# A change to a kernel

A Trainium2 kernel in raw Bass. Each change is traced through the code before it is run; then its result is given, and at the end why.

## The inputs

The reference program's inputs, by name, type and shape:

~~~text
x: float32 [8, 512, 256]
ctx_1024: float32 [8, 512, 256]
L0_attn_Wq: float32 [256, 256]
L0_attn_bq: float32 [256]
L0_attn_Wk: float32 [256, 256]
L0_attn_bk: float32 [256]
L0_attn_Wv: float32 [256, 256]
L0_attn_bv: float32 [256]
L0_attn_Wp: float32 [256, 256]
L0_attn_bp: float32 [256]
L0_xattn_W_Q: float32 [16, 256, 64]
L0_xattn_W_K: float32 [16, 256, 64]
L0_xattn_W_V: float32 [16, 256, 64]
L0_xattn_W_O: float32 [16, 64, 256]
L0_xattn_b_Q: float32 [16, 64]
L0_xattn_b_K: float32 [16, 64]
L0_xattn_b_V: float32 [16, 64]
L0_xattn_b_O: float32 [256]
L0_ffn_Wg: float32 [8, 256]
L0_ffn_W1: float32 [8, 512, 256]
L0_ffn_b1: float32 [8, 512]
L0_ffn_W2: float32 [8, 512, 256]
L0_ffn_b2: float32 [8, 512]
L0_ffn_W3: float32 [8, 256, 512]
L0_ffn_b3: float32 [8, 256]
~~~

## The kernel

This version passes the check below. Parts that the changes do not touch are left out, as marked.

~~~python
from contextlib import ExitStack
import numpy as np
import concourse.bass as bass
from concourse import mybir
F32 = mybir.dt.float32
BF16 = mybir.dt.bfloat16
FP8 = mybir.dt.float8e4
U32 = mybir.dt.uint32
I32 = mybir.dt.int32
ALU = mybir.AluOpType
ACT = mybir.ActivationFunctionType
AX_X = mybir.AxisListType.X
P = 128
NB, SEQ, DIM = 8, 512, 256
TOK = NB * SEQ
TT = SEQ // P
DC = DIM // P
LIN_D = 16
HEADS, HD = 16, 64
PAIRS = HEADS // 2
INNER = HEADS * HD
STEPS = PAIRS * TT
NE, FF, TOPK = 8, 512, 2
FC = FF // P
ROWTILES = TOK // P
MOE_TILES = TOK * TOPK // P + NE - 1
LIST_COLS = MOE_TILES + 2
DUMP = TOK * TOPK
EPS = 1e-5
FAR = 1e30
C_IDENT, C_CAUSAL, C_TRI, C_BLOCK, C_IOTA, C_LANE = 0, P, 2 * P, 3 * P, 4 * P, 5 * P
C_COLS = 5 * P + 8
# ... lines 33 to 43 left out
    t[:, C_LANE + 3] = 2 * np.arange(P) + 2
    t[:, C_LANE + 4] = -0.5
    t[:, C_LANE + 5] = -0.5
    t[:, C_LANE + 6] = -0.5
    t[:, C_LANE + 7] = -0.5
    return t
def at(i, per, k):
    return i * per + k
def decoder_kernel(nc, x, xT, cT, Wq, Wk, Wv, Wp, bq, bk, bv, bp, WQ, WK, WV, WO, bQ, bK, bV, bO,
                   WgT, W1T, b1, W2T, b2, W3T, b3, consts, out):
    x2_d = nc.dram_tensor("x2_rows", (TOK, DIM), F32, kind="Internal").ap()
    y_d = nc.dram_tensor("expert_rows", (DUMP + P, DIM), F32, kind="Internal").ap()
    with ExitStack() as ctx:
        def sb(name, shape, dt=F32):
            return ctx.enter_context(nc.sbuf_tensor(name, shape, dt))
        def sem(name):
            return ctx.enter_context(nc.semaphore(name))
        PS = ctx.enter_context(nc.psum_tensor("PS", [P, 8, 512], F32))
        cst = sb("cst", [P, C_COLS])
        ident = cst[:, C_IDENT:C_IDENT + P]
        ident_b = sb("ident_b", [P, P], BF16)
        causal_b = sb("causal_b", [P, P], BF16)
# ... lines 66 to 69 left out
        w1_sb = sb("w1_sb", [P, NE * DC * FF])
        ARENA = 40 * 1024
        arena = sb("arena", [P, ARENA])
        used = [0, 0]
        def view(stage, *shape, dt=F32):
            n = int(np.prod(shape)) * (4 if dt in (F32, U32, I32) else 2 if dt == BF16 else 1) // 4
            a = used[stage]
            used[stage] += n
            assert used[stage] <= ARENA, used
            v = arena[:, a:a + n]
            if dt != F32:
                v = v.bitcast(dt)
            if len(shape) > 1:
                names = "abc"[:len(shape)]
                v = v.rearrange(f"p ({' '.join(names)}) -> p {' '.join(names)}",
                                **dict(zip(names[1:], shape[1:])))
            return v
# ... lines 87 to 102 left out
        x1q_s = view(0, TT, DIM, dt=FP8)
        x1qT_s = view(0, DC, SEQ, dt=BF16)
        stats, mv, rstd = view(0, TT, 8), view(0, TT, 2), view(0, TT)
        QT, KT = view(0, 2, SEQ), view(0, 2, SEQ)
        V_s = view(0, 2, TT, P)
        ZT = view(0, PAIRS, SEQ)
        prob, pnorm = view(0, 2, 2, SEQ), view(0, 2, 2, SEQ)
        smin, ssum, sinv = view(0, 2, 2), view(0, 2, 2), view(0, 2, 2)
        PT = [view(0, TT, SEQ) for _ in range(4)]
        used[0] -= 4 * TT * SEQ
        kv_s = view(0, TT, 2 * DIM)
        ek_s, rk_s = view(0, TT, DIM), view(0, TT, DIM)
        eq_s, rq_s = view(0, DC, SEQ), view(0, DC, SEQ)
        qe_s, qm_s = view(0, DC, SEQ), view(0, DC, SEQ)
        x2T_s = rk_s.rearrange("p a b -> p (a b)").rearrange("p (a b) -> p a b", a=DC)
        stage_w = [prob.rearrange("p a b c -> p (a b c)"), pnorm.rearrange("p a b c -> p (a b c)")]
        w2_sb = view(1, NE * DC * FF)
        w3_sb = view(1, NE * FC * DIM)
        b1_b, b2_b, b3_b = view(1, NE * FF), view(1, NE * FF), view(1, NE * DIM)
        mark = used[1]
        top = view(1, ROWTILES, NE)
        topi = view(1, ROWTILES, NE, dt=U32)
# ... lines 125 to 128 left out
        before = view(1, ROWTILES, NE)
# ... lines 130 to 146 left out
        xgT = sb("xgT", [P, 2, DIM])
# ... lines 148 to 161 left out
        p_xt, p_proj, p_s, p_t, p_z = sem("x1qT_mm"), sem("proj_mm"), sem("score_mm"), sem("probT_mm"), sem("z_mm")
        p_y2, p_x2t, p_lg = sem("attn_out_mm"), sem("x2T_mm"), sem("logit_mm")
        a_q, a_k, a_m, a_xt, a_kq = sem("q_exp_relu"), sem("k_exp_relu"), sem("kTvW_sb"), sem("x1qT_sb"), sem("KQ_sb")
        a_e, a_t, a_x2t = sem("exp_done"), sem("probT0_sb"), sem("x2T_sb")
# ... lines 166 to 168 left out
        d_min, d_inv, d_t, d_v, d_z, d_x2, d_lg = sem("row_min"), sem("row_inv"), sem("probT1_sb"), sem("V_sb"), sem("Z_sb"), sem("x2_rows_sb"), sem("logits_sb")
        g_ca, g_cq, g_res, g_ve, g_rs, g_n, g_res2 = sem("ctx_added"), sem("ctx_rounded"), sem("x_plus_bias"), sem("var_eps"), sem("rstd"), sem("prob_normed"), sem("x1_plus_bias")
# ... lines 171 to 174 left out
        m_xt, m_xs, m_g, m_v, m_ht, m_o = sem("xgT_mm"), sem("xgT_sb"), sem("g_mm"), sem("v_mm"), sem("hT_mm"), sem("o_mm")
        m_gb, m_vb, m_si_, m_h, m_hs, m_yo = sem("g_bias"), sem("v_bias"), sem("silu"), sem("h_sb"), sem("hT_sb"), sem("yo_sb")
        c_mix, c_pre, c_st, c_mv, c_ve, c_rs, c_o = sem("mix_half"), sem("mix_pre"), sem("mix_stats"), sem("mix_mv"), sem("mix_ve"), sem("mix_rstd"), sem("mix_out")
        s_passed = sem("waits_passed")
        def wait_alone(eng, semaphore, value):
            eng.wait_ge(semaphore, value)
            eng.sem_inc(s_passed, 1)
        def tile(u, k):
            return u * 2 + k, u + k // 2, k % 2
        block = ctx.enter_context(nc.Block())
        ds = bass.ds
        N_WRAW = 12
        raw_w = [(w, wt, k, n) for w, wt in ((WQ, wQ), (WK, wK), (WV, wV)) for k in range(DC) for n in range(2)]
        @block.sync
        def _(sp):
            sp.dma_start(cst[:, :], consts).then_inc(s_const, 16)
            def load_batch(i):
                sp.dma_start(xT_s, xT[:, ds(i * SEQ, SEQ)].rearrange("(c p) t -> p c t", p=P)).then_inc(s_xT, 16)
                sp.dma_start(cT_s, cT[:, ds(i * SEQ, SEQ)].rearrange("(c p) t -> p c t", p=P)).then_inc(s_cT, 16)
                sp.dma_start(xr_s, x[ds(i * SEQ, SEQ), :].rearrange("(a p) d -> p a d", p=P)).then_inc(s_xr, 16)
            for w, dst in ((Wq, wq), (Wk, wk), (Wv, wv), (Wp, wp)):
                sp.dma_start(dst, w.rearrange("(c p) n -> p c n", p=P)).then_inc(s_wlin, 16)
            sp.dma_start(bq_c, bq.rearrange("(c p) -> p c", p=P), allow_slow_non_contiguous=True).then_inc(s_wlin, 16)
            sp.dma_start(bkv_b[:, 0:DIM], bk.partition_broadcast(P)).then_inc(s_wlin, 16)
            sp.dma_start(bkv_b[:, DIM:2 * DIM], bv.partition_broadcast(P)).then_inc(s_wlin, 16)
# ... lines 200 to 214 left out
            def store_x2(i):
                sp.wait_ge(d_x2, at(i, TT, TT))
                sp.dma_start(x2_d[ds(i * SEQ, SEQ), :].rearrange("(a p) d -> p a d", p=P), x2_s).then_inc(s_x2out, 16)
# ... lines 218 to 234 left out
            sp.dma_start(b3_b, b3.partition_broadcast(P)).then_inc(s_w23, 16)
            sp.wait_ge(m_out[0], 16 * ((MOE_TILES + 1) // 2))
            sp.wait_ge(m_out[1], 16 * (MOE_TILES // 2))
            def load_mix(i, h):
                sp.dma_start(yy[:, h], y_d[ds(i * SEQ * TOPK, SEQ * TOPK), :]
                             .rearrange("(a p j) d -> p a (j d)", p=P, j=TOPK)).then_inc(c_in[h], 16)
                sp.dma_start(xx[:, h], x2_d[ds(i * SEQ, SEQ), :].rearrange("(a p) d -> p a d", p=P)).then_inc(c_in[h], 16)
            load_mix(0, 0)
            load_mix(1, 1)
            for i in range(NB):
                sp.wait_ge(c_o, TT * (i + 1))
                sp.dma_start(out[i * SEQ:(i + 1) * SEQ, :].rearrange("(a p) d -> p a d", p=P), oo[:, i % 2]).then_inc(s_out[i % 2], 16)
                if i + 2 < NB:
                    load_mix(i + 2, i % 2)
# ... lines 249 to 251 left out
        def _(pe):
            mm = nc.tensor.matmul
            def linear_attention(i):
# ... lines 255 to 287 left out
                last.then_inc(p_xt, 1)
            def proj_k(i, p):
                if p == 0:
                    pe.wait_ge(g_cq, at(i, 1, 1))
                else:
                    pe.wait_ge(d_v, at(i, PAIRS, p))
                for k in range(DC):
                    last = mm(PS[:, 7, :], wK[:, k, p * P:(p + 1) * P], cq_s[:, k, :], start=k == 0, stop=k == DC - 1)
                last.then_inc(p_proj, 1)
            def proj_q(i, p):
                pe.wait_ge(a_kq, at(i, 2 * PAIRS, 2 * p + 1))
                if p == 0:
                    pe.wait_ge(a_xt, at(i, 1, 1))
                for k in range(DC):
                    last = mm(PS[:, 7, :], wQ[:, k, p * P:(p + 1) * P], x1qT_s[:, k, :], start=k == 0, stop=k == DC - 1)
                last.then_inc(p_proj, 1)
            def proj_v(i, p):
                pe.wait_ge(a_kq, at(i, 2 * PAIRS, 2 * p + 2))
                for t in range(TT):
                    for k in range(DC):
                        last = mm(PS[:, 7, t * P:(t + 1) * P], cq_s[:, k, t * P:(t + 1) * P], wV[:, k, p * P:(p + 1) * P],
                                  start=k == 0, stop=k == DC - 1)
                last.then_inc(p_proj, 1)
            def scores(i, s):
                p, t = divmod(s, TT)
                n = (t + 1) * P
                if t == 0:
                    pe.wait_ge(a_kq, at(i, 2 * PAIRS, 2 * p + 2))
                if s >= 2:
                    pe.wait_ge(a_e, at(i, 2 * STEPS, 2 * (s - 1)))
                for e in range(2):
                    bank = 2 * (s % 2) + e
                    mm(PS[:, bank, 0:n], QT[e * HD:(e + 1) * HD, p % 2, t * P:(t + 1) * P], KT[e * HD:(e + 1) * HD, p % 2, 0:n],
                       start=True, stop=False)
                    last = mm(PS[:, bank, n - P:n], ident_b[:, :], causal_b[:, :], start=False, stop=True)
                last.then_inc(p_s, 1)
            def transposes(i, s):
                p, t = divmod(s, TT)
                pe.wait_ge(g_n, at(i, STEPS, s + 1))
                if s >= 1:
                    pe.wait_ge(a_t, at(i, STEPS, s))
                    pe.wait_ge(d_t, at(i, STEPS, s))
                for e in range(2):
                    for j in range(t + 1):
                        last = nc.tensor.transpose(PS[:, 4 + e, j * P:(j + 1) * P], pnorm[:, s % 2, e, j * P:(j + 1) * P], ident)
                last.then_inc(p_t, 1)
            def weighted(i, p):
                pe.wait_ge(a_t, at(i, STEPS, TT * (p + 1)))
                pe.wait_ge(d_t, at(i, STEPS, TT * (p + 1)))
                pe.wait_ge(d_v, at(i, PAIRS, p + 1))
                if p >= 1:
                    pe.wait_ge(d_z, at(i, PAIRS, p))
                for j in range(TT):
                    for e in range(2):
                        last = mm(PS[e * HD:(e + 1) * HD, 6, j * P:SEQ], V_s[:, p % 2, j, e * HD:(e + 1) * HD],
                                  PT[2 * (p % 2) + e][:, j, j * P:SEQ], start=j == 0, stop=j == TT - 1)
                last.then_inc(p_z, 1)
            def attention(i):
                proj_k(i, 0)
                proj_q(i, 0)
                proj_v(i, 0)
                scores(i, 0)
                scores(i, 1)
                for s in range(STEPS):
                    p, t = divmod(s, TT)
                    if s + 2 < STEPS:
                        scores(i, s + 2)
                    transposes(i, s)
                    if p + 1 < PAIRS and t < 3:
                        (proj_k, proj_q, proj_v)[t](i, p + 1)
                    if t == 0 and p >= 1:
                        weighted(i, p - 1)
                weighted(i, PAIRS - 1)
            def attention_output(i):
                pe.wait_ge(d_z, at(i, PAIRS, PAIRS))
                for t in range(TT):
                    for p in range(PAIRS):
                        last = mm(PS[:, t // 2, (t % 2) * DIM:(t % 2 + 1) * DIM], ZT[:, p, t * P:(t + 1) * P], wO[:, p, :],
                                  start=p == 0, stop=p == PAIRS - 1)
                    last.then_inc(p_y2, 1)
                pe.wait_ge(d_x2, at(i, TT, TT))
                for k in range(DC):
                    for t in range(TT):
                        last = nc.tensor.transpose(PS[:, 2 + k, t * P:(t + 1) * P], x2_s[:, t, k * P:(k + 1) * P], ident)
                last.then_inc(p_x2t, 1)
                pe.wait_ge(a_x2t, at(i, 1, 1))
                for t in range(TT):
                    for k in range(DC):
                        last = mm(PS[:, 4, t * NE:(t + 1) * NE], x2T_s[:, k, t * P:(t + 1) * P], wg[:, k, :],
                                  start=k == 0, stop=k == DC - 1)
                last.then_inc(p_lg, 1)
                pe.wait_ge(d_lg, at(i, 1, 1))
# ... lines 380 to 389 left out
            mm(PS[:, 0, 0:ROWTILES * NE], tri_b[:, :], both_b, start=True, stop=True)
            mm(PS[:, 1, 0:ROWTILES * NE], ones_b[:, :], both_b, start=True, stop=True).then_inc(r_pre, 1)
            for n in range(ROWTILES * TOPK):
                pe.wait_ge(r_hot, n + 2)
                mm(PS[:, 2, 0:2 * LIST_COLS], lane_hot[:, n % 2, :], code_hot[:, n % 2, :],
                   start=n == 0, stop=n == ROWTILES * TOPK - 1).then_inc(r_list, 1)
            def expert_of(s):
                return pe.value_load(expert[0:1, ds(s, 1)], min_val=0, max_val=NE - 1)
            def tokensT(s, nth, h):
                pe.wait_ge(m_in[h], at(nth, 16, 16))
                for k in range(DC):
                    last = nc.tensor.transpose(PS[:, 0, k * P:(k + 1) * P], xg[:, h, k * P:(k + 1) * P], ident)
                last.then_inc(m_xt, 1)
            def up(s, nth, h):
                e = expert_of(s)
                pe.wait_ge(m_xs, at(s, 1, 1))
                for bank, w, done in ((1 + h, w1_sb, m_g), (3 + h, w2_sb, m_v)):
                    for k in range(DC):
                        last = mm(PS[:, bank, :], xgT[:, h, k * P:(k + 1) * P], w[:, ds(e * (DC * FF) + k * FF, FF)],
                                  start=k == 0, stop=k == DC - 1)
                    last.then_inc(done, 1)
            def down(s, nth, h):
                e = expert_of(s)
                pe.wait_ge(m_h, at(s, 1, 1))
                for f in range(FC):
                    last = nc.tensor.transpose(PS[:, 5, f * P:(f + 1) * P], h_s[:, h, f * P:(f + 1) * P], ident)
                last.then_inc(m_ht, 1)
                pe.wait_ge(m_hs, at(s, 1, 1))
                for f in range(FC):
                    last = mm(PS[:, 6, 0:DIM], hT_s[:, f * P:(f + 1) * P], w3_sb[:, ds(e * (FC * DIM) + f * DIM, DIM)],
                              start=f == 0, stop=f == FC - 1)
                last.then_inc(m_o, 1)
            pe.wait_ge(r_tab, 1)
            pe.wait_ge(s_w1, 16)
            pe.wait_ge(s_w23, 16 * 5)
            tokensT(*tile(0, 0))
            up(*tile(0, 0))
            tokensT(*tile(0, 1))
            with pe.Fori(0, (MOE_TILES - 1) // 2) as u:
                for k in (1, 2):
                    up(*tile(u, k))
                    down(*tile(u, k - 1))
                    tokensT(*tile(u, k + 1))
            pe.wait_ge(m_yo, MOE_TILES - 1)
            down(*tile(0, MOE_TILES - 1))
        @block.scalar
        def _(act):
            A = nc.scalar.activation
            def linear_attention(i):
                for m in range(DC):
                    act.wait_ge(p_q, at(i, DC, m + 1))
                    A(eq_s[:, m, :], PS[:, m, :], ACT.Exp, bias=bq_c[:, m:m + 1])
                    A(rq_s[:, m, :], PS[:, m, :], ACT.Relu, bias=bq_c[:, m:m + 1]).then_inc(a_q, 1)
                for t in range(TT):
                    act.wait_ge(d_kv, at(i, TT, t + 1))
                    A(ek_s[:, t, :], kv_s[:, t, 0:DIM], ACT.Exp)
                    A(rk_s[:, t, :], kv_s[:, t, 0:DIM], ACT.Relu).then_inc(a_k, 1)
                act.wait_ge(p_m, at(i, 1, 1))
                A(m_s.rearrange("p a b -> p (a b)"), PS[:, 7, :], ACT.Copy).then_inc(a_m, 1)
            def proj(i, p, which):
                act.wait_ge(p_proj, at(i, 3 * PAIRS, 3 * p + which + 1))
                if which == 0:
                    A(KT[:, p % 2, :], PS[:, 7, :], ACT.Identity, bias=bK_c[:, p:p + 1]).then_inc(a_kq, 1)
                else:
                    A(QT[:, p % 2, :], PS[:, 7, :], ACT.Identity, bias=nbQ[:, p:p + 1], scale=-1.0 / HD ** 0.5).then_inc(a_kq, 1)
            def exps(i, s):
                n = (s % TT + 1) * P
                act.wait_ge(d_min, at(i, STEPS, s + 1))
                for e in range(2):
                    A(prob[:, s % 2, e, 0:n], PS[:, 2 * (s % 2) + e, 0:n], ACT.Exp, bias=smin[:, s % 2, e:e + 1], scale=-1.0,
                      accum_out=ssum[:, s % 2, e:e + 1]).then_inc(a_e, 1)
            def attention(i):
                proj(i, 0, 0)
                act.wait_ge(p_xt, at(i, 1, 1))
                A(x1qT_s, PS[:, 2:4, :], ACT.Copy).then_inc(a_xt, 1)
                proj(i, 0, 1)
                exps(i, 0)
                exps(i, 1)
                for s in range(STEPS):
                    p, t = divmod(s, TT)
                    act.wait_ge(p_t, at(i, STEPS, s + 1))
                    A(PT[2 * (p % 2)][:, 0:t + 1, t * P:(t + 1) * P],
                      PS[:, 4, 0:(t + 1) * P].rearrange("p (a b) -> p a b", b=P), ACT.Copy).then_inc(a_t, 1)
                    if s + 2 < STEPS:
                        exps(i, s + 2)
                    if p + 1 < PAIRS and t < 2:
                        proj(i, p + 1, t)
                act.wait_ge(p_x2t, at(i, 1, 1))
                A(x2T_s, PS[:, 2:4, :], ACT.Copy).then_inc(a_x2t, 1)
            act.wait_ge(s_wlin, 16 * 8)
            act.wait_ge(s_wo, 16 * 6)
            A(nbQ, bQ_c, ACT.Copy, scale=-1.0 / HD ** 0.5).then_inc(s_cb, 1)
            act.wait_ge(s_cb, 4)
            with act.Fori(0, NB) as i:
                linear_attention(i)
                attention(i)
            act.wait_ge(r_d, 3)
            A(gates[:, 1, :], choice[:, 0, :], ACT.Exp).then_inc(r_e, 1)
            def silu(s, nth, h):
                act.wait_ge(m_gb, at(s, 1, 1))
                A(silu_s[:, h, :], g_s[:, h, :], ACT.Silu).then_inc(m_si_, 1)
            def hidden(s, nth, h):
                act.wait_ge(m_ht, at(s, 1, 1))
                A(hT_s, PS[:, 5, :], ACT.Copy).then_inc(m_hs, 1)
            silu(*tile(0, 0))
            with act.Fori(0, (MOE_TILES - 1) // 2) as u:
                for k in (1, 2):
                    silu(*tile(u, k))
                    hidden(*tile(u, k - 1))
            hidden(*tile(0, MOE_TILES - 1))
        @block.vector
        def _(ve):
            V = nc.vector
            def layer_stats(n0, pre, st, mvt, done_pre, done_st, done_mv):
                for t in range(TT):
                    ve.wait_ge(done_pre, n0 + t + 1)
                    V.bn_stats(st[:, t, 0:6], pre[:, t, :]).then_inc(done_st, 1)
                for t in range(TT):
                    wait_alone(ve, done_st, n0 + t + 1)
                    V.bn_aggr(mvt[:, t, :], st[:, t, 0:6]).then_inc(done_mv, 1)
            def linear_attention(i):
# ... lines 511 to 513 left out
                for t in range(TT):
                    ve.wait_ge(a_k, at(i, TT, t + 1))
                    V.scalar_tensor_tensor(k_s[:, t, :], ek_s[:, t, :], 1.0, rk_s[:, t, :], ALU.min, ALU.add).then_inc(d_kf, 1)
                ve.wait_ge(a_q, at(i, DC, DC))
                V.scalar_tensor_tensor(q_s, eq_s, 1.0, rq_s, ALU.min, ALU.add).then_inc(d_qf, 1)
                ve.wait_ge(p_bd, at(i, 1, 1))
                V.tensor_tensor(bd_s, PS[:, 6, 0:DIM].rearrange("p (a b) -> p a b", b=P),
                                cst[:, C_BLOCK:C_BLOCK + P].unsqueeze(1).to_broadcast([P, DC, P]), ALU.mult).then_inc(d_bd, 1)
                ve.wait_ge(s_cT, at(i, 16, 16))
                V.tensor_scalar(qe_s.bitcast(U32), cT_s.bitcast(U32), 0x7F800000, None, ALU.bitwise_and).then_inc(d_ce, 1)
                ve.wait_ge(d_ce, at(i, 1, 1))
                V.tensor_scalar(qm_s, qe_s, 2.0 ** -6, 1.5 * 2.0 ** 20, ALU.max, ALU.mult).then_inc(d_cm, 1)
                ve.wait_ge(g_res, at(i, 1, 1))
                for t in range(TT):
# ... lines 528 to 532 left out
                for t in range(TT):
                    V.tensor_scalar(x1q_s[:, t, :], pre_s[:, t, :], mv[:, t, 0:1], rstd[:, t:t + 1], ALU.subtract, ALU.mult,
                                    saturate=False).then_inc(d_xq, 1)
                for t in range(TT):
                    V.tensor_scalar(x1_s[:, t, :], pre_s[:, t, :], mv[:, t, 0:1], rstd[:, t:t + 1], ALU.subtract, ALU.mult)\
                     .then_inc(d_x1, 1)
            def proj_v(i, p):
                ve.wait_ge(p_proj, at(i, 3 * PAIRS, 3 * p + 3))
                V.tensor_tensor(V_s[:, p % 2], PS[:, 7, :].rearrange("p (a b) -> p a b", b=P),
                                bV_b[:, p * P:(p + 1) * P].unsqueeze(1).to_broadcast([P, TT, P]), ALU.add).then_inc(d_v, 1)
            def row_min(i, s):
                n = (s % TT + 1) * P
                ve.wait_ge(p_s, at(i, STEPS, s + 1))
                V.tensor_reduce(smin[:, s % 2, :], PS[:, 2 * (s % 2):2 * (s % 2) + 2, 0:n], AX_X, ALU.min).then_inc(d_min, 1)
            def row_inv(i, s):
                ve.wait_ge(a_e, at(i, 2 * STEPS, 2 * s + 2))
                V.reciprocal(sinv[:, s % 2, :], ssum[:, s % 2, :]).then_inc(d_inv, 1)
            def z_rows(i, p):
                ve.wait_ge(p_z, at(i, PAIRS, p + 1))
                V.tensor_copy(ZT[:, p, :], PS[:, 6, :]).then_inc(d_z, 1)
            def attention(i):
                proj_v(i, 0)
                row_min(i, 0)
                row_min(i, 1)
                row_inv(i, 0)
                for s in range(STEPS):
                    p, t = divmod(s, TT)
                    if s + 1 < STEPS:
                        row_inv(i, s + 1)
                    if s + 2 < STEPS:
                        row_min(i, s + 2)
                    ve.wait_ge(p_t, at(i, STEPS, s + 1))
                    V.tensor_copy(PT[2 * (p % 2) + 1][:, 0:t + 1, t * P:(t + 1) * P],
                                  PS[:, 5, 0:(t + 1) * P].rearrange("p (a b) -> p a b", b=P)).then_inc(d_t, 1)
                    if p + 1 < PAIRS and t == 2:
                        proj_v(i, p + 1)
                    if t == 0 and p >= 1:
                        z_rows(i, p - 1)
                z_rows(i, PAIRS - 1)
            def attention_output(i):
                ve.wait_ge(g_res2, at(i, 1, 1))
                for t in range(TT):
                    ve.wait_ge(p_y2, at(i, TT, t // 2 * 2 + 2))
                    V.tensor_tensor(x1_s[:, t, :], PS[:, t // 2, (t % 2) * DIM:(t % 2 + 1) * DIM], res_s[:, t, :],
                                    ALU.add).then_inc(d_pre, 1)
                layer_stats(at(i, 2 * TT, TT), x1_s, stats, mv, d_pre, d_st, d_mv)
                ve.wait_ge(g_rs, at(i, 2, 2))
                wait_alone(ve, s_x2out, at(i, 16, 16))
                for t in range(TT):
                    V.tensor_scalar(x2_s[:, t, :], x1_s[:, t, :], mv[:, t, 0:1], rstd[:, t:t + 1], ALU.subtract, ALU.mult)\
                     .then_inc(d_x2, 1)
                ve.wait_ge(p_lg, at(i, 1, 1))
                V.tensor_copy(logits[:, ds(i * TT, TT), :], PS[:, 4, 0:TT * NE].rearrange("p (a b) -> p a b", b=NE))\
                 .then_inc(d_lg, 1)
            ve.wait_ge(s_const, 16)
            V.tensor_copy(ident_b[:, :], ident)
            V.tensor_copy(causal_b[:, :], cst[:, C_CAUSAL:C_CAUSAL + P]).then_inc(s_cb, 1)
            V.memset(ones_b[:, :], 1.0).then_inc(s_cb, 1)
            V.tensor_copy(tri_b[:, :], cst[:, C_TRI:C_TRI + P]).then_inc(s_cb, 1)
# ... lines 592 to 614 left out
            def done(ins):
                ins.then_inc(r_d, 1)
                step[0] += 1
                ve.wait_ge(r_d, step[0])
# ... lines 619 to 678 left out
            for n in range(ROWTILES * TOPK):
# ... lines 680 to 686 left out
                V.tensor_scalar(code_hot[:, n % 2, LIST_COLS:], cst[:, C_IOTA:C_IOTA + LIST_COLS], tile_f[:, col:col + 1],
                                float(t), ALU.is_equal, ALU.mult).then_inc(r_hot, 1)
            ve.wait_ge(r_list, ROWTILES * TOPK)
            done(V.tensor_copy(hi_s, PS[:, 2, LIST_COLS:2 * LIST_COLS]))
# ... lines 691 to 698 left out
            V.tensor_copy(hi_s, expert_f).then_inc(r_tab, 1)
            def expert_of(s):
                return ve.value_load(expert[0:1, ds(s, 1)], min_val=0, max_val=NE - 1)
            def tokensT(s, nth, h):
                ve.wait_ge(m_xt, at(s, 1, 1))
                V.tensor_copy(xgT[:, h, :], PS[:, 0, 0:DIM]).then_inc(m_xs, 1)
            def gated(s, nth, h):
                e = expert_of(s)
                ve.wait_ge(m_g, at(s, 1, 1))
                V.tensor_tensor(g_s[:, h, :], PS[:, 1 + h, :], b1_b[:, ds(e * FF, FF)], ALU.add).then_inc(m_gb, 1)
                ve.wait_ge(m_v, at(s, 1, 1))
                V.tensor_tensor(v_s[:, h, :], PS[:, 3 + h, :], b2_b[:, ds(e * FF, FF)], ALU.add).then_inc(m_vb, 1)
                ve.wait_ge(m_si_, at(s, 1, 1))
                ve.wait_ge(m_vb, at(s, 1, 1))
                V.tensor_tensor(h_s[:, h, :], silu_s[:, h, :], v_s[:, h, :], ALU.mult).then_inc(m_h, 1)
            def rows_out(s, nth, h, wait=True):
                e = expert_of(s)
                ve.wait_ge(m_o, at(s, 1, 1))
                if wait:
                    ve.wait_ge(m_out[h], nth * 16)
                V.tensor_tensor(yo[:, h, :], PS[:, 6, 0:DIM], b3_b[:, ds(e * DIM, DIM)], ALU.add).then_inc(m_yo, 1)
            ve.wait_ge(s_w23, 16 * 5)
            tokensT(*tile(0, 0))
            gated(*tile(0, 0))
            tokensT(*tile(0, 1))
            for k in (1, 2):
                gated(*tile(0, k))
                rows_out(*tile(0, k - 1), wait=False)
                tokensT(*tile(0, k + 1))
            with ve.Fori(1, (MOE_TILES - 1) // 2) as u:
                for k in (1, 2):
                    gated(*tile(u, k))
                    rows_out(*tile(u, k - 1))
                    tokensT(*tile(u, k + 1))
            rows_out(*tile(0, MOE_TILES - 1))
            for i in range(NB):
                h = i % 2
                ve.wait_ge(c_in[h], 32 * (i // 2 + 1))
                for t in range(TT):
                    V.scalar_tensor_tensor(zz[:, h, t, :], yy[:, h, t, 0:DIM], gates[:, 0, i * TT + t:i * TT + t + 1], xx[:, h, t, :],
                                           ALU.mult, ALU.add).then_inc(c_mix, 1)
                for t in range(TT):
                    ve.wait_ge(c_mix, i * TT + t + 1)
                    V.scalar_tensor_tensor(xx[:, h, t, :], yy[:, h, t, DIM:2 * DIM], gates[:, 1, i * TT + t:i * TT + t + 1],
                                           zz[:, h, t, :], ALU.mult, ALU.add).then_inc(c_pre, 1)
                layer_stats(i * TT, xx[:, h], stats4, mv4, c_pre, c_st, c_mv)
                ve.wait_ge(c_rs, i + 1)
# ... lines 746 to 751 left out
        def _(po):
            G = nc.gpsimd
            half = cst[:, C_LANE + 4:C_LANE + 8]
            def rsqrt(out_, mvt, ve_sem, n, done):
                G.tensor_scalar(out_, mvt[:, :, 1], EPS, 1.0, ALU.add, ALU.mult).then_inc(ve_sem, 1)
                wait_alone(po, ve_sem, n)
                G.tensor_tensor(out_, out_, half, ALU.pow).then_inc(done, 1)
            po.wait_ge(s_const, 16)
            po.wait_ge(s_wlin, 16 * 8)
            po.wait_ge(s_wo, 16 * 6)
            with po.Fori(0, NB) as i:
                po.wait_ge(s_xr, at(i, 16, 16))
                G.tensor_tensor(res_s, xr_s, bp_b.unsqueeze(1).to_broadcast([P, TT, DIM]), ALU.add).then_inc(g_res, 1)
                po.wait_ge(d_cm, at(i, 1, 1))
                G.tensor_tensor(qe_s, cT_s, qm_s, ALU.add).then_inc(g_ca, 1)
                po.wait_ge(g_ca, at(i, 1, 1))
                G.tensor_tensor(cq_s, qe_s, qm_s, ALU.subtract).then_inc(g_cq, 1)
                wait_alone(po, d_mv, at(i, 2 * TT, TT))
                rsqrt(rstd, mv, g_ve, at(i, 2, 1), g_rs)
                for s in range(STEPS):
                    n = (s % TT + 1) * P
                    wait_alone(po, d_inv, at(i, STEPS, s + 1))
                    for e in range(2):
                        last = G.tensor_scalar(pnorm[:, s % 2, e, 0:n], prob[:, s % 2, e, 0:n], sinv[:, s % 2, e:e + 1], 1.0,
                                               ALU.mult, ALU.mult)
                    last.then_inc(g_n, 1)
                    if s == 1:
                        po.wait_ge(d_x1, at(i, TT, TT))
                        G.tensor_tensor(res_s, x1_s, bO_b.unsqueeze(1).to_broadcast([P, TT, DIM]), ALU.add).then_inc(g_res2, 1)
                wait_alone(po, d_mv, at(i, 2 * TT, 2 * TT))
                rsqrt(rstd, mv, g_ve, at(i, 2, 2), g_rs)
            def gather(s, nth, h):
                G.tensor_copy(g_idx[:, h:h + 1], gather_l[:, ds(s, 1)]).then_inc(m_gi, 1)
                wait_alone(po, m_gi, at(s, 1, 1))
                G.indirect_dma_start(out=xg[:, h, :], out_offset=None, in_=x2_d,
                                     in_offset=bass.IndirectOffsetOnAxis(ap=g_idx[:, h:h + 1], axis=0)).then_inc(m_in[h], 16)
            def scatter(s, nth, h, first=False, second=False):
                if not (first or second):
                    po.wait_ge(m_out[h], nth * 16)
                G.tensor_copy(s_idx[:, h:h + 1], scatter_l[:, ds(s, 1)]).then_inc(m_si, 1)
                po.wait_ge(m_si, at(s, 1, 1))
                if not first:
                    po.wait_ge(m_out[1 - h], (nth + h) * 16)
                wait_alone(po, m_yo, at(s, 1, 1))
                G.indirect_dma_start(out=y_d, out_offset=bass.IndirectOffsetOnAxis(ap=s_idx[:, h:h + 1], axis=0),
                                     in_=yo[:, h, :], in_offset=None).then_inc(m_out[h], 16)
            def transposed(s, nth, h):
                po.wait_ge(m_xt, at(s, 1, 1))
            po.wait_ge(r_tab, 1)
            po.wait_ge(s_x2out, 16 * (NB + 1))
            gather(*tile(0, 0))
            gather(*tile(0, 1))
# ... lines 804 to 814 left out
            scatter(*tile(0, MOE_TILES - 1))
            po.wait_ge(m_in[0], 16 * ((LIST_COLS + 1) // 2))
            po.wait_ge(m_in[1], 16 * (LIST_COLS // 2))
            for i in range(NB):
                po.wait_ge(c_mv, TT * (i + 1))
                rsqrt(rstd4, mv4, c_ve, i + 1, c_rs)
_IN = ["x", "xT", "cT", "Wq", "Wk", "Wv", "Wp", "bq", "bk", "bv", "bp", "WQ", "WK", "WV", "WO", "bQ", "bK", "bV", "bO",
       "WgT", "W1T", "b1", "W2T", "b2", "W3T", "b3", "consts"]
def kernel(x, ctx_1024, L0_attn_Wq, L0_attn_bq, L0_attn_Wk, L0_attn_bk, L0_attn_Wv, L0_attn_bv, L0_attn_Wp, L0_attn_bp,
# ... lines 824 to 829 left out
    def cols(w):
        return np.asarray(w).transpose(1, 0, 2).reshape(DIM, INNER)
    arrays = dict(
        x=x.reshape(TOK, DIM), xT=x.reshape(TOK, DIM).T, cT=ctx_1024.reshape(TOK, DIM).T,
        Wq=L0_attn_Wq, Wk=L0_attn_Wk, Wv=L0_attn_Wv, Wp=L0_attn_Wp, bq=L0_attn_bq, bk=L0_attn_bk, bv=L0_attn_bv, bp=L0_attn_bp,
        WQ=cols(L0_xattn_W_Q), WK=cols(L0_xattn_W_K), WV=cols(L0_xattn_W_V), WO=np.asarray(L0_xattn_W_O).reshape(INNER, DIM),
# ... lines 836 to 842 left out
    args = {n: nc.dram_tensor(f"in_{n}", a.shape, mybir.dt.from_np(a.dtype), kind="ExternalInput").ap() for n, a in arrays.items()}
    out = nc.dram_tensor("out_rows", (TOK, DIM), F32, kind="ExternalOutput").ap()
# ... lines 845 to 848 left out
~~~

## The check

Each version is built for the chip and then run in the instruction-level simulator with its race detector on. The run must end, and the outputs must be finite and agree with the reference within bounds. A version can fail by a data race, a semaphore race, a deadlock, NaN or inf, wrong values, a read of memory that it has not written, or a refusal by the build. The simulator fills memory that was never written with NaN and refuses most reads of bytes that still belong to an earlier tile.

## Change 1, to the kernel above

~~~diff
--- before.py
+++ after.py
@@ -19,7 +19,8 @@
 HEADS, HD = 16, 64
 PAIRS = HEADS // 2
 INNER = HEADS * HD
-STEPS = PAIRS * TT
+UNITS = HEADS * TT
+ORDER = (3, 0, 2, 1)
 NE, FF, TOPK = 8, 512, 2
 FC = FF // P
 ROWTILES = TOK // P
@@ -47,6 +48,8 @@
     t[:, C_LANE + 6] = -0.5
     t[:, C_LANE + 7] = -0.5
     return t
+def unit(u):
+    return u // (2 * TT), ORDER[u // 2 % TT], u % 2
 def at(i, per, k):
     return i * per + k
 def decoder_kernel(nc, x, xT, cT, Wq, Wk, Wv, Wp, bq, bk, bv, bp, WQ, WK, WV, WO, bQ, bK, bV, bO,
@@ -106,8 +109,8 @@
         QT, KT = view(0, 2, SEQ), view(0, 2, SEQ)
         V_s = view(0, 2, TT, P)
         ZT = view(0, PAIRS, SEQ)
-        prob, pnorm = view(0, 2, 2, SEQ), view(0, 2, 2, SEQ)
-        smin, ssum, sinv = view(0, 2, 2), view(0, 2, 2), view(0, 2, 2)
+        prob, pnorm = view(0, 4, SEQ), view(0, 4, SEQ)
+        smin, ssum, sinv = view(0, 4), view(0, 4), view(0, 4)
         PT = [view(0, TT, SEQ) for _ in range(4)]
         used[0] -= 4 * TT * SEQ
         kv_s = view(0, TT, 2 * DIM)
@@ -115,7 +118,7 @@
         eq_s, rq_s = view(0, DC, SEQ), view(0, DC, SEQ)
         qe_s, qm_s = view(0, DC, SEQ), view(0, DC, SEQ)
         x2T_s = rk_s.rearrange("p a b -> p (a b)").rearrange("p (a b) -> p a b", a=DC)
-        stage_w = [prob.rearrange("p a b c -> p (a b c)"), pnorm.rearrange("p a b c -> p (a b c)")]
+        stage_w = [prob.rearrange("p a b -> p (a b)"), pnorm.rearrange("p a b -> p (a b)")]
         w2_sb = view(1, NE * DC * FF)
         w3_sb = view(1, NE * FC * DIM)
         b1_b, b2_b, b3_b = view(1, NE * FF), view(1, NE * FF), view(1, NE * DIM)
@@ -308,32 +311,28 @@
                         last = mm(PS[:, 7, t * P:(t + 1) * P], cq_s[:, k, t * P:(t + 1) * P], wV[:, k, p * P:(p + 1) * P],
                                   start=k == 0, stop=k == DC - 1)
                 last.then_inc(p_proj, 1)
-            def scores(i, s):
-                p, t = divmod(s, TT)
+            def scores(i, u):
+                p, t, e = unit(u)
                 n = (t + 1) * P
-                if t == 0:
+                if u % (2 * TT) == 0:
                     pe.wait_ge(a_kq, at(i, 2 * PAIRS, 2 * p + 2))
-                if s >= 2:
-                    pe.wait_ge(a_e, at(i, 2 * STEPS, 2 * (s - 1)))
-                for e in range(2):
-                    bank = 2 * (s % 2) + e
-                    mm(PS[:, bank, 0:n], QT[e * HD:(e + 1) * HD, p % 2, t * P:(t + 1) * P], KT[e * HD:(e + 1) * HD, p % 2, 0:n],
-                       start=True, stop=False)
-                    last = mm(PS[:, bank, n - P:n], ident_b[:, :], causal_b[:, :], start=False, stop=True)
-                last.then_inc(p_s, 1)
-            def transposes(i, s):
-                p, t = divmod(s, TT)
-                pe.wait_ge(g_n, at(i, STEPS, s + 1))
-                if s >= 1:
-                    pe.wait_ge(a_t, at(i, STEPS, s))
-                    pe.wait_ge(d_t, at(i, STEPS, s))
-                for e in range(2):
-                    for j in range(t + 1):
-                        last = nc.tensor.transpose(PS[:, 4 + e, j * P:(j + 1) * P], pnorm[:, s % 2, e, j * P:(j + 1) * P], ident)
+                if u >= 4:
+                    pe.wait_ge(a_e, at(i, UNITS, u - 3))
+                bank = u % 4
+                mm(PS[:, bank, 0:n], QT[e * HD:(e + 1) * HD, p % 2, t * P:(t + 1) * P], KT[e * HD:(e + 1) * HD, p % 2, 0:n],
+                   start=True, stop=False)
+                mm(PS[:, bank, n - P:n], ident_b[:, :], causal_b[:, :], start=False, stop=True).then_inc(p_s, 1)
+            def transposes(i, u):
+                p, t, e = unit(u)
+                pe.wait_ge(g_n, at(i, UNITS, u + 1))
+                if u >= 2:
+                    pe.wait_ge((a_t, d_t)[e], at(i, UNITS // 2, u // 2))
+                for j in range(t + 1):
+                    last = nc.tensor.transpose(PS[:, 4 + e, j * P:(j + 1) * P], pnorm[:, u % 4, j * P:(j + 1) * P], ident)
                 last.then_inc(p_t, 1)
             def weighted(i, p):
-                pe.wait_ge(a_t, at(i, STEPS, TT * (p + 1)))
-                pe.wait_ge(d_t, at(i, STEPS, TT * (p + 1)))
+                pe.wait_ge(a_t, at(i, UNITS // 2, TT * (p + 1)))
+                pe.wait_ge(d_t, at(i, UNITS // 2, TT * (p + 1)))
                 pe.wait_ge(d_v, at(i, PAIRS, p + 1))
                 if p >= 1:
                     pe.wait_ge(d_z, at(i, PAIRS, p))
@@ -346,16 +345,16 @@
                 proj_k(i, 0)
                 proj_q(i, 0)
                 proj_v(i, 0)
-                scores(i, 0)
-                scores(i, 1)
-                for s in range(STEPS):
-                    p, t = divmod(s, TT)
-                    if s + 2 < STEPS:
-                        scores(i, s + 2)
-                    transposes(i, s)
-                    if p + 1 < PAIRS and t < 3:
-                        (proj_k, proj_q, proj_v)[t](i, p + 1)
-                    if t == 0 and p >= 1:
+                for u in range(4):
+                    scores(i, u)
+                for u in range(UNITS):
+                    p, n = divmod(u, 2 * TT)
+                    if u + 4 < UNITS:
+                        scores(i, u + 4)
+                    transposes(i, u)
+                    if p + 1 < PAIRS and n in (0, 1, 2):
+                        (proj_k, proj_q, proj_v)[n](i, p + 1)
+                    if n == 1 and p >= 1:
                         weighted(i, p - 1)
                 weighted(i, PAIRS - 1)
             def attention_output(i):
@@ -400,20 +399,25 @@
                 for k in range(DC):
                     last = nc.tensor.transpose(PS[:, 0, k * P:(k + 1) * P], xg[:, h, k * P:(k + 1) * P], ident)
                 last.then_inc(m_xt, 1)
-            def up(s, nth, h):
+            def up(s, h, bank, w, done):
                 e = expert_of(s)
+                for k in range(DC):
+                    last = mm(PS[:, bank + h, :], xgT[:, h, k * P:(k + 1) * P], w[:, ds(e * (DC * FF) + k * FF, FF)],
+                              start=k == 0, stop=k == DC - 1)
+                last.then_inc(done, 1)
+            def up_g(s, nth, h):
                 pe.wait_ge(m_xs, at(s, 1, 1))
-                for bank, w, done in ((1 + h, w1_sb, m_g), (3 + h, w2_sb, m_v)):
-                    for k in range(DC):
-                        last = mm(PS[:, bank, :], xgT[:, h, k * P:(k + 1) * P], w[:, ds(e * (DC * FF) + k * FF, FF)],
-                                  start=k == 0, stop=k == DC - 1)
-                    last.then_inc(done, 1)
-            def down(s, nth, h):
-                e = expert_of(s)
+                up(s, h, 1, w1_sb, m_g)
+            def up_v(s, nth, h):
+                up(s, h, 3, w2_sb, m_v)
+            def hiddenT(s, nth, h):
                 pe.wait_ge(m_h, at(s, 1, 1))
                 for f in range(FC):
                     last = nc.tensor.transpose(PS[:, 5, f * P:(f + 1) * P], h_s[:, h, f * P:(f + 1) * P], ident)
                 last.then_inc(m_ht, 1)
+            def down(s, nth, h, bank_read, value):
+                e = expert_of(s)
+                pe.wait_ge(bank_read, value)
                 pe.wait_ge(m_hs, at(s, 1, 1))
                 for f in range(FC):
                     last = mm(PS[:, 6, 0:DIM], hT_s[:, f * P:(f + 1) * P], w3_sb[:, ds(e * (FC * DIM) + f * DIM, DIM)],
@@ -423,15 +427,18 @@
             pe.wait_ge(s_w1, 16)
             pe.wait_ge(s_w23, 16 * 5)
             tokensT(*tile(0, 0))
-            up(*tile(0, 0))
+            up_g(*tile(0, 0))
             tokensT(*tile(0, 1))
+            up_v(*tile(0, 0))
             with pe.Fori(0, (MOE_TILES - 1) // 2) as u:
                 for k in (1, 2):
-                    up(*tile(u, k))
-                    down(*tile(u, k - 1))
+                    up_g(*tile(u, k))
+                    hiddenT(*tile(u, k - 1))
                     tokensT(*tile(u, k + 1))
-            pe.wait_ge(m_yo, MOE_TILES - 1)
-            down(*tile(0, MOE_TILES - 1))
+                    up_v(*tile(u, k))
+                    down(*tile(u, k - 1), m_xs, at(tile(u, k + 1)[0], 1, 1))
+            hiddenT(*tile(0, MOE_TILES - 1))
+            down(*tile(0, MOE_TILES - 1), m_yo, MOE_TILES - 1)
         @block.scalar
         def _(act):
             A = nc.scalar.activation
@@ -452,28 +459,29 @@
                     A(KT[:, p % 2, :], PS[:, 7, :], ACT.Identity, bias=bK_c[:, p:p + 1]).then_inc(a_kq, 1)
                 else:
                     A(QT[:, p % 2, :], PS[:, 7, :], ACT.Identity, bias=nbQ[:, p:p + 1], scale=-1.0 / HD ** 0.5).then_inc(a_kq, 1)
-            def exps(i, s):
-                n = (s % TT + 1) * P
-                act.wait_ge(d_min, at(i, STEPS, s + 1))
-                for e in range(2):
-                    A(prob[:, s % 2, e, 0:n], PS[:, 2 * (s % 2) + e, 0:n], ACT.Exp, bias=smin[:, s % 2, e:e + 1], scale=-1.0,
-                      accum_out=ssum[:, s % 2, e:e + 1]).then_inc(a_e, 1)
+            def exps(i, u):
+                n = (unit(u)[1] + 1) * P
+                act.wait_ge(d_min, at(i, UNITS, u + 1))
+                A(prob[:, u % 4, 0:n], PS[:, u % 4, 0:n], ACT.Exp, bias=smin[:, u % 4:u % 4 + 1], scale=-1.0,
+                  accum_out=ssum[:, u % 4:u % 4 + 1]).then_inc(a_e, 1)
             def attention(i):
                 proj(i, 0, 0)
                 act.wait_ge(p_xt, at(i, 1, 1))
                 A(x1qT_s, PS[:, 2:4, :], ACT.Copy).then_inc(a_xt, 1)
                 proj(i, 0, 1)
-                exps(i, 0)
-                exps(i, 1)
-                for s in range(STEPS):
-                    p, t = divmod(s, TT)
-                    act.wait_ge(p_t, at(i, STEPS, s + 1))
-                    A(PT[2 * (p % 2)][:, 0:t + 1, t * P:(t + 1) * P],
-                      PS[:, 4, 0:(t + 1) * P].rearrange("p (a b) -> p a b", b=P), ACT.Copy).then_inc(a_t, 1)
-                    if s + 2 < STEPS:
-                        exps(i, s + 2)
-                    if p + 1 < PAIRS and t < 2:
-                        proj(i, p + 1, t)
+                for u in range(4):
+                    exps(i, u)
+                for u in range(UNITS):
+                    p, t, e = unit(u)
+                    n = u % (2 * TT)
+                    if e == 0:
+                        act.wait_ge(p_t, at(i, UNITS, u + 1))
+                        A(PT[2 * (p % 2)][:, 0:t + 1, t * P:(t + 1) * P],
+                          PS[:, 4, 0:(t + 1) * P].rearrange("p (a b) -> p a b", b=P), ACT.Copy).then_inc(a_t, 1)
+                    if u + 4 < UNITS:
+                        exps(i, u + 4)
+                    if p + 1 < PAIRS and n in (0, 1):
+                        proj(i, p + 1, n)
                 act.wait_ge(p_x2t, at(i, 1, 1))
                 A(x2T_s, PS[:, 2:4, :], ACT.Copy).then_inc(a_x2t, 1)
             act.wait_ge(s_wlin, 16 * 8)
@@ -494,8 +502,8 @@
             silu(*tile(0, 0))
             with act.Fori(0, (MOE_TILES - 1) // 2) as u:
                 for k in (1, 2):
+                    hidden(*tile(u, k - 1))
                     silu(*tile(u, k))
-                    hidden(*tile(u, k - 1))
             hidden(*tile(0, MOE_TILES - 1))
         @block.vector
         def _(ve):
@@ -540,33 +548,35 @@
                 ve.wait_ge(p_proj, at(i, 3 * PAIRS, 3 * p + 3))
                 V.tensor_tensor(V_s[:, p % 2], PS[:, 7, :].rearrange("p (a b) -> p a b", b=P),
                                 bV_b[:, p * P:(p + 1) * P].unsqueeze(1).to_broadcast([P, TT, P]), ALU.add).then_inc(d_v, 1)
-            def row_min(i, s):
-                n = (s % TT + 1) * P
-                ve.wait_ge(p_s, at(i, STEPS, s + 1))
-                V.tensor_reduce(smin[:, s % 2, :], PS[:, 2 * (s % 2):2 * (s % 2) + 2, 0:n], AX_X, ALU.min).then_inc(d_min, 1)
-            def row_inv(i, s):
-                ve.wait_ge(a_e, at(i, 2 * STEPS, 2 * s + 2))
-                V.reciprocal(sinv[:, s % 2, :], ssum[:, s % 2, :]).then_inc(d_inv, 1)
+            def row_min(i, u):
+                n = (unit(u)[1] + 1) * P
+                ve.wait_ge(p_s, at(i, UNITS, u + 1))
+                V.tensor_reduce(smin[:, u % 4:u % 4 + 1], PS[:, u % 4, 0:n], AX_X, ALU.min).then_inc(d_min, 1)
+            def row_inv(i, u):
+                ve.wait_ge(a_e, at(i, UNITS, u + 1))
+                V.reciprocal(sinv[:, u % 4:u % 4 + 1], ssum[:, u % 4:u % 4 + 1]).then_inc(d_inv, 1)
             def z_rows(i, p):
                 ve.wait_ge(p_z, at(i, PAIRS, p + 1))
                 V.tensor_copy(ZT[:, p, :], PS[:, 6, :]).then_inc(d_z, 1)
             def attention(i):
                 proj_v(i, 0)
-                row_min(i, 0)
-                row_min(i, 1)
+                for u in range(4):
+                    row_min(i, u)
                 row_inv(i, 0)
-                for s in range(STEPS):
-                    p, t = divmod(s, TT)
-                    if s + 1 < STEPS:
-                        row_inv(i, s + 1)
-                    if s + 2 < STEPS:
-                        row_min(i, s + 2)
-                    ve.wait_ge(p_t, at(i, STEPS, s + 1))
-                    V.tensor_copy(PT[2 * (p % 2) + 1][:, 0:t + 1, t * P:(t + 1) * P],
-                                  PS[:, 5, 0:(t + 1) * P].rearrange("p (a b) -> p a b", b=P)).then_inc(d_t, 1)
-                    if p + 1 < PAIRS and t == 2:
+                for u in range(UNITS):
+                    p, t, e = unit(u)
+                    n = u % (2 * TT)
+                    if u + 1 < UNITS:
+                        row_inv(i, u + 1)
+                    if u + 4 < UNITS:
+                        row_min(i, u + 4)
+                    if e == 1:
+                        ve.wait_ge(p_t, at(i, UNITS, u + 1))
+                        V.tensor_copy(PT[2 * (p % 2) + 1][:, 0:t + 1, t * P:(t + 1) * P],
+                                      PS[:, 5, 0:(t + 1) * P].rearrange("p (a b) -> p a b", b=P)).then_inc(d_t, 1)
+                    if p + 1 < PAIRS and n == 2:
                         proj_v(i, p + 1)
-                    if t == 0 and p >= 1:
+                    if n == 1 and p >= 1:
                         z_rows(i, p - 1)
                 z_rows(i, PAIRS - 1)
             def attention_output(i):
@@ -702,10 +712,12 @@
             def tokensT(s, nth, h):
                 ve.wait_ge(m_xt, at(s, 1, 1))
                 V.tensor_copy(xgT[:, h, :], PS[:, 0, 0:DIM]).then_inc(m_xs, 1)
-            def gated(s, nth, h):
+            def gate_bias(s, nth, h):
                 e = expert_of(s)
                 ve.wait_ge(m_g, at(s, 1, 1))
                 V.tensor_tensor(g_s[:, h, :], PS[:, 1 + h, :], b1_b[:, ds(e * FF, FF)], ALU.add).then_inc(m_gb, 1)
+            def gated(s, nth, h):
+                e = expert_of(s)
                 ve.wait_ge(m_v, at(s, 1, 1))
                 V.tensor_tensor(v_s[:, h, :], PS[:, 3 + h, :], b2_b[:, ds(e * FF, FF)], ALU.add).then_inc(m_vb, 1)
                 ve.wait_ge(m_si_, at(s, 1, 1))
@@ -719,17 +731,20 @@
                 V.tensor_tensor(yo[:, h, :], PS[:, 6, 0:DIM], b3_b[:, ds(e * DIM, DIM)], ALU.add).then_inc(m_yo, 1)
             ve.wait_ge(s_w23, 16 * 5)
             tokensT(*tile(0, 0))
+            gate_bias(*tile(0, 0))
+            tokensT(*tile(0, 1))
             gated(*tile(0, 0))
-            tokensT(*tile(0, 1))
             for k in (1, 2):
+                gate_bias(*tile(0, k))
+                tokensT(*tile(0, k + 1))
                 gated(*tile(0, k))
                 rows_out(*tile(0, k - 1), wait=False)
-                tokensT(*tile(0, k + 1))
             with ve.Fori(1, (MOE_TILES - 1) // 2) as u:
                 for k in (1, 2):
+                    gate_bias(*tile(u, k))
+                    tokensT(*tile(u, k + 1))
                     gated(*tile(u, k))
                     rows_out(*tile(u, k - 1))
-                    tokensT(*tile(u, k + 1))
             rows_out(*tile(0, MOE_TILES - 1))
             for i in range(NB):
                 h = i % 2
@@ -768,14 +783,12 @@
                 G.tensor_tensor(cq_s, qe_s, qm_s, ALU.subtract).then_inc(g_cq, 1)
                 wait_alone(po, d_mv, at(i, 2 * TT, TT))
                 rsqrt(rstd, mv, g_ve, at(i, 2, 1), g_rs)
-                for s in range(STEPS):
-                    n = (s % TT + 1) * P
-                    wait_alone(po, d_inv, at(i, STEPS, s + 1))
-                    for e in range(2):
-                        last = G.tensor_scalar(pnorm[:, s % 2, e, 0:n], prob[:, s % 2, e, 0:n], sinv[:, s % 2, e:e + 1], 1.0,
-                                               ALU.mult, ALU.mult)
-                    last.then_inc(g_n, 1)
-                    if s == 1:
+                for u in range(UNITS):
+                    n = (unit(u)[1] + 1) * P
+                    wait_alone(po, d_inv, at(i, UNITS, u + 1))
+                    G.tensor_scalar(pnorm[:, u % 4, 0:n], prob[:, u % 4, 0:n], sinv[:, u % 4:u % 4 + 1], 1.0,
+                                    ALU.mult, ALU.mult).then_inc(g_n, 1)
+                    if u == 3:
                         po.wait_ge(d_x1, at(i, TT, TT))
                         G.tensor_tensor(res_s, x1_s, bO_b.unsqueeze(1).to_broadcast([P, TT, DIM]), ALU.add).then_inc(g_res2, 1)
                 wait_alone(po, d_mv, at(i, 2 * TT, 2 * TT))
~~~

### Trace

**1. Hunks in order.**
- Constants: `STEPS` becomes `UNITS` = 128; `ORDER = (3, 0, 2, 1)` and `unit(u)` give pair, row tile and head.
- `prob, pnorm` become [4, SEQ] and `smin, ssum, sinv` become [4], with the same bytes; `stage_w` is re-flattened.
- PE attention: one head per unit, banks `u % 4` for scores and `4 + e` for transposes; `a_e`, `g_n`, `a_t`, `d_t`, `p_s`, `p_t` are recounted.
- PE MoE: `up` splits into `up_g`/`up_v`, and `down` into `hiddenT`/`down` with a passed wait.
- ACT: `exps` per unit; a `p_t` wait only when `e == 0`; `hidden` before `silu`.
- DVE: `row_min` and `row_inv` per unit; a `p_t` wait only when `e == 1`; `gate_bias` split out and `tokensT` moved.
- Pool: normalisation per unit; the residual add at `u == 3`.

**2. Shapes and names.** Is `stage_w` the same size? 2·2·512 = 4·512 = 2048 elements, so yes. `smin[:, u % 4:u % 4 + 1]` is [P,1], a legal reduce output and a legal bias. In the normalisation Pool reads only `prob` and `sinv` and writes `pnorm`, all in SBUF, so the Trainium skill's rule in "PSUM — Partial Sum Buffer" that GpSimd cannot touch PSUM is kept. `UNITS` replaces every visible `STEPS`.

**3. Row order 3, 0, 2, 1.** Could `weighted` read an unwritten part of `PT`? It reads `PT[...][:, j, j * P:SEQ]`. Tile t writes blocks j ≤ t at columns t·P, so over all four t the columns from j·P upward are filled. `weighted(i, p - 1)` waits for `a_t` and `d_t` at `TT * p`, meaning all four tiles of each head. Order inside the pair is irrelevant.

**4. Score banks and row statistics.** `scores(i, u)` with u ≥ 4 waits `a_e >= u - 3`, so `exps(u-4)` has read bank `u % 4`. `row_min(u-4)` has also finished, because that exp waited on `d_min`. For u = 4 the wait value is 1; for u = 127 it is 124.
- `smin[u % 4]` is overwritten by `row_min(u+4)`, which waits `p_s >= u + 5`. That follows `a_e >= u + 1`, so the exp that reads it has ended.
- `ssum[u % 4]` is overwritten by `exps(u+4)`, behind `row_min(u+4)`, which DVE issues after `row_inv(u)`; Pool's `d_inv` is not needed for this slot.

**5. Transpose banks.** Unit 2 writes bank 4 after `a_t >= 1`; unit 3 writes bank 5 after `d_t >= 1`. Bank 4 is read in attention only by ACT and bank 5 only by DVE, so `(a_t, d_t)[e]` names the right reader. At u = 127, `d_t >= 63` covers unit 125.

**6. `prob`: who frees a slot?** The writer is ACT, `A(prob[:, u % 4, 0:n], ...)`. The reader is Pool, `G.tensor_scalar(pnorm[:, u % 4, 0:n], prob[:, u % 4, 0:n], ...)`, announced by `g_n`. The old code ran `exps(i, s + 2)` after `act.wait_ge(p_t, at(i, STEPS, s + 1))`; that wait followed `g_n >= s + 1`, so Pool had left the slot.

In the new loop the wait is under `if e == 0`, while `exps(i, u + 4)` runs for both parities. By hand, at i = 0:
- u = 0: ACT waits `p_t >= 1`. Transposes of unit 0 waited `g_n >= 1`, so Pool has read `prob` slot 0; `exps(4)` overwrites slot 0 safely.
- u = 1: `e == 1`, so there is no `p_t` wait. `exps(5)` waits only `d_min >= 6` and overwrites slot 1, which Pool reads for unit 1.

Is unit 1's Pool read ordered by another path to `d_min >= 6`? `row_min(5)` waits `p_s >= 6`. On PE, `scores(i, 5)` stands at the head of iteration u = 1, before `transposes(i, 1)`. It waits `a_e >= 2`, which is ACT's own progress. The preceding PE work is `transposes(i, 0)`, which needs `g_n >= 1`, and `proj_k(i, 1)`, which needs `d_v >= 1`. Neither needs `g_n >= 2`.

DVE's path before `row_min(5)` holds `row_inv(1)`, `row_min(4)` and `row_inv(2)`, none of which waits on Pool; its first `p_t` wait, for 2, comes after `row_min(5)`. ACT's `proj(i, 1, 0)` at u = 0 waits for `proj_k`, which also precedes unit 1's transposes.

So nothing orders Pool's read of `prob[:, 1, 0:512]` (unit 1, t = 3) against ACT's write by `exps(5)` of `prob[:, 1, 0:384]`: `unit(5)` is t = 2, n = 384. The bytes overlap. Middle trip: u = 65 has ACT covered by `p_t >= 65`, thus `g_n >= 65`, one short of the 66 needed. Last: u = 123 writes `exps(127)` with the same gap. The finding stands for every odd u up to 123.

**7. `pnorm` and `sinv`.** Pool's unit u+4 overwrites `pnorm[u % 4]` after `d_inv >= u + 5`. `row_inv(u+4)` sits in DVE iteration u+3, after a wait `p_t >= u + 2` or `u + 3`, so the transposes of unit u have finished. The same wait frees `sinv`; both slots are closed.

**8. Deadlock in attention.** PE `proj_q` at n = 1 needs ACT's `proj` from n = 0, which needs `exps(u+4)`, which needs `row_min` in the same DVE trip, before DVE's next `p_t` wait. `weighted` at n = 1 comes before DVE's `z_rows` needs it. Every wait points backwards.

**9. MoE.** In trip k, `up_g(k)` waits `m_xs >= k + 1`, which frees bank 0 for `tokensT(k+1)`. `xgT` slot `(k+1) % 2` was last read by `up_v(k-1)`, issued before `tokensT(k+1)`; the TensorE page says matmuls complete in program order, and DVE waits `m_xt`.

Bank 6: `down(k-1)` waits `m_xs >= k + 2`; DVE places `rows_out(k-2)` before `tokensT(k+1)`, in strict FIFO, so the bank is read. `hidden(0)` before `silu(1)` needs `m_h` of tile 0, which needs `silu(0)`, already issued. No cycle appears.

**10. Left-out lines.** Parts of the constants, kernel and `linear_attention` are left out; step 6 uses none of them.

**11. Forecast.** The only fault found is the `prob` slot reused by ACT at odd u without Pool's completion. It is met first at u = 1 of batch 0 and is missing from the ordering on every schedule, though values may come out right when Pool is quick. The race detector should report two unordered accesses to `prob` in SBUF, before any value comparison.

Verdict before the run: it fails with a data race (chance of passing: 4 in 100).

### Result

The version failed with a data race.

~~~text
RaceCondition: Single-core race (core 0)
WRITE(arena) without proper synchronization with prior op READ(arena) which is Pool instruction #12, but this WRITE is only synchronized with Pool instructions through #11.
Prior Instruction I-4074 :  PL TensorScalarPtr out=[dt.float32@arena_set+30294:[[40960, 128], [1, 512]]] in=[dt.float32@arena_set+28246:[[40960, 128], [1, 512]], dt.float32@arena_set+31839:[[40960, 128], [1, 1]], 1] op0=AluOpType.mult reverse0=False op1=AluOpType.mult reverse1=False apply_transpose=False is_tensor_scalar_addr=False is_scalar_tensor_tensor=False is_tensor_tensor_scan=False negate_second_output=False  update:S[prob_normed]++1
Current Instruction I-1796 : ACT Activation wait:S[row_min]>=R[Activation_tmp_1793] out=[dt.float32@arena_set+28246:[[40960, 128], [1, 384]], dt.float32@arena_set+31835:[[40960, 128], [1, 1]]] in=[dt.float32@PS_set+512:[[4096, 128], [1, 384]], dt.float32@arena_set+31831:[[40960, 128], [1, 1]], -1, 0] func=ActivationFunctionType.Exp  update:S[exp_done]++1
~~~

## Trying a fix

Step 6 found this fault. ACT's write at `arena_set+28246`, 384 wide, from `PS_set+512`, is `exps(5)` on `prob` slot 1; instruction #12 is Pool's 512-wide read for unit 1. A repair must make `exps(u)` wait for `g_n` of unit u - 4, for either parity.

~~~diff
--- before.py
+++ after.py
@@ -462,4 +462,6 @@
             def exps(i, u):
                 n = (unit(u)[1] + 1) * P
+                if u >= 4:
+                    act.wait_ge(g_n, at(i, UNITS, u - 3))
                 act.wait_ge(d_min, at(i, UNITS, u + 1))
                 A(prob[:, u % 4, 0:n], PS[:, u % 4, 0:n], ACT.Exp, bias=smin[:, u % 4:u % 4 + 1], scale=-1.0,
~~~

`exps(5)` now waits for `g_n >= 2`, so Pool has left slot 1; `exps(127)` waits for 124, which covers unit 123. The new wait adds no cycle: Pool's unit u - 4 needs `row_inv(u - 4)`, which DVE issues in trip u - 5, behind only earlier ACT work. The remaining risk is a second fault in the reordered expert loop, whose Pool lines are partly left out. Chance of passing: 88 in 100.

The patched version passed the check.

The run confirms that the added wait closes the race; it was not run on a chip. The patch cures the fault and gives up only the unsafe overlap. "`exps(127)` waits for 124" is false: `UNITS` is 64, so `exps(63)` waits for 60. Even units were already covered by `p_t`; waiting on `p_t` in every trip would also do. "only earlier ACT work" omits PE waits, and `row_inv(0)` precedes the loop.

## Why change 1 failed

The deciding rule, from the Trainium skill's page "Trainium Architecture — The Big Picture", is that engines are ordered only through semaphores and unsynchronised access is a real hazard. Before the change, the `p_t` wait stood in every step ahead of `exps(i, s + 2)` and carried `g_n`. After it, at odd u, neither that wait nor another path orders `exps(i, u + 4)` after Pool's read of unit u. A chip could therefore normalise unit 5's exponentials as unit 1's (not run).

The trace in hindsight. The forecast was right. Step 6 decided it: it asked who frees a `prob` slot and followed ACT, DVE and PE up to `exps(5)`. Its case at u = 1 holds, but its later counts do not. Step 1 is false in `UNITS` = 128: `HEADS * TT` is 16 · 4 = 64. So u = 127 in steps 4 and 5, and u = 65, u = 123 and `exps(127)` in step 6, name units or trips that do not exist. The last unit is 63, with waits `a_e >= 60` and `d_t >= 31`, the latter covering unit 61. A middle trip is u = 33, with 33 against the 34 needed, and the last writer's trip is u = 59, which issues `exps(63)`. The relations in those steps hold for the units that exist, so the verdict does not change. The patched version adds only the wait on `g_n`, so the simulator also accepts what steps 4, 5, 7, 8 and 9 closed; that settles nothing for the chip. The message shows only the first overlap; the other odd units were not tested apart.

To carry over. When a per-step loop is split into finer units and a wait becomes conditional on parity, list every buffer that wait freed indirectly. Then check, for each parity, that the writer is still ordered after the reader's completion on the other engine, by its own wait or through a chain of other waits.
